# A change to a kernel

A Trainium2 kernel in Tile for eight cores. Each change is traced through the code before it is run; then its result is given, and at the end why.

## The reference

~~~python
import numpy as np
import jax
import jax.numpy as jnp
def _softmax(x, axis=-1):
    return jax.nn.softmax(x, axis=axis)
def _gelu(x):
    return jax.nn.gelu(x, approximate=True)
def _silu(x):
    return jax.nn.silu(x)
def _sigmoid(x):
    return jax.nn.sigmoid(x)
def _layernorm(x, axis=-1, eps=1e-05):
    m = jnp.mean(x, axis=axis, keepdims=True)
    v = jnp.var(x, axis=axis, keepdims=True)
    return (x - m) / jnp.sqrt(v + eps)
def _scatter_add(tgt, idx, src, axis=0):
    return tgt.at[idx].add(src)
def _segment_sum(src, seg, n):
    return jax.ops.segment_sum(src, seg, n)
kernel_name = 'mk_adj_resnorm_d1_adj_r2_423bc6'
def setup_float32(seed: int=0):
    np.random.seed(seed)
    _w = jnp.asarray
    def _rec_inputs():
        import jax
        import jax.numpy as jnp
        _gk = jax.random.key(0)
        x = -0.0001538 + 1 * jax.random.normal(jax.random.fold_in(_gk, 1), (16, 512, 384), jnp.float32)
        _a = jax.random.bernoulli(jax.random.fold_in(_gk, 2), 0.0078125, (16, 512, 512))
        _a = jnp.logical_or(_a, jnp.swapaxes(_a, -1, -2))
        _a = jnp.logical_or(_a, jnp.eye(512, dtype=bool))
        _af = _a.astype(jnp.float32)
        _af = _af * jax.random.uniform(jax.random.fold_in(_gk, 3), (16, 512, 512), jnp.float32, 0.05, 5.06092)
        adj = _af
        return (x, adj)
    x, adj = _rec_inputs()
    def _L0_gnn_setup():
        import jax, jax.numpy as jnp
        import numpy as np
        D_MODEL = 384
        NHEADS = 8
        D_FF = 1536
        B, N = (8, 512)
        EPS = 1e-06
        def _rmsnorm(x, alpha, gamma):
            x = x * jax.lax.rsqrt(jnp.mean(x * x, axis=-1, keepdims=True) + EPS)
            return alpha * x + gamma
        key = jax.random.key(0)
        ks = jax.random.split(key, 10)
        d, f = (D_MODEL, D_FF)
        s = 1.0 / np.sqrt(d)
        inp = {'x': jax.random.normal(ks[0], (B, N, d), dtype=jnp.float32), 'attn_bias': jax.random.normal(ks[1], (B, N, N), dtype=jnp.float32), 'wq': jax.random.normal(ks[2], (d, d), dtype=jnp.float32) * s, 'bq': jnp.zeros((d,), jnp.float32), 'wk': jax.random.normal(ks[3], (d, d), dtype=jnp.float32) * s, 'bk': jnp.zeros((d,), jnp.float32), 'wv': jax.random.normal(ks[4], (d, d), dtype=jnp.float32) * s, 'bv': jnp.zeros((d,), jnp.float32), 'wo': jax.random.normal(ks[5], (d, d), dtype=jnp.float32) * s, 'bo': jnp.zeros((d,), jnp.float32), 'w1': jax.random.normal(ks[6], (d, f), dtype=jnp.float32) * s, 'b1': jnp.zeros((f,), jnp.float32), 'w2': jax.random.normal(ks[7], (f, d), dtype=jnp.float32) * (1.0 / np.sqrt(f)), 'b2': jnp.zeros((d,), jnp.float32), 'alpha1': jnp.ones((d,), jnp.float32), 'gamma1': jnp.ones((d,), jnp.float32), 'alpha2': jnp.ones((d,), jnp.float32), 'gamma2': jnp.ones((d,), jnp.float32)}
        return inp
    _L0_gnn_all = _L0_gnn_setup()
    _L0_gnn_in = {k: v for k, v in _L0_gnn_all.items() if k in ('wq', 'bq', 'wk', 'bk', 'wv', 'bv', 'wo', 'bo', 'w1', 'b1', 'w2', 'b2', 'alpha1', 'gamma1', 'alpha2', 'gamma2')}
    del _L0_gnn_all
    return {'x': x, 'adj': adj, 'L0_gnn_wq': _L0_gnn_in['wq'], 'L0_gnn_bq': _L0_gnn_in['bq'], 'L0_gnn_wk': _L0_gnn_in['wk'], 'L0_gnn_bk': _L0_gnn_in['bk'], 'L0_gnn_wv': _L0_gnn_in['wv'], 'L0_gnn_bv': _L0_gnn_in['bv'], 'L0_gnn_wo': _L0_gnn_in['wo'], 'L0_gnn_bo': _L0_gnn_in['bo'], 'L0_gnn_w1': _L0_gnn_in['w1'], 'L0_gnn_b1': _L0_gnn_in['b1'], 'L0_gnn_w2': _L0_gnn_in['w2'], 'L0_gnn_b2': _L0_gnn_in['b2'], 'L0_gnn_alpha1': _L0_gnn_in['alpha1'], 'L0_gnn_gamma1': _L0_gnn_in['gamma1'], 'L0_gnn_alpha2': _L0_gnn_in['alpha2'], 'L0_gnn_gamma2': _L0_gnn_in['gamma2']}
def reference_float32(x, adj, L0_gnn_wq, L0_gnn_bq, L0_gnn_wk, L0_gnn_bk, L0_gnn_wv, L0_gnn_bv, L0_gnn_wo, L0_gnn_bo, L0_gnn_w1, L0_gnn_b1, L0_gnn_w2, L0_gnn_b2, L0_gnn_alpha1, L0_gnn_gamma1, L0_gnn_alpha2, L0_gnn_gamma2):
    import jax
    import jax.numpy as jnp
    def _L0_gnn_ref(x, attn_bias, wq, bq, wk, bk, wv, bv, wo, bo, w1, b1, w2, b2, alpha1, gamma1, alpha2, gamma2):
        import jax, jax.numpy as jnp
        import numpy as np
        D_MODEL = 384
        NHEADS = 8
        D_FF = 1536
        B, N = (8, 512)
        EPS = 1e-06
        def _rmsnorm(x, alpha, gamma):
            x = x * jax.lax.rsqrt(jnp.mean(x * x, axis=-1, keepdims=True) + EPS)
            return alpha * x + gamma
        b, n, d = x.shape
        h = NHEADS
        dh = d // h
        scaling = dh ** (-0.5)
        def split_heads(t):
            return t.reshape(b, n, h, dh).transpose(0, 2, 1, 3)
        q = split_heads(x @ wq + bq)
        k = split_heads(x @ wk + bk)
        v = split_heads(x @ wv + bv)
        scores = jnp.einsum('bhqd,bhkd->bhqk', q, k) * scaling
        scores = scores + attn_bias[:, None, :, :]
        attn = jax.nn.softmax(scores, axis=-1)
        ctx = jnp.einsum('bhij,bhjd->bhid', attn, v)
        ctx = ctx.transpose(0, 2, 1, 3).reshape(b, n, d)
        attn_out = ctx @ wo + bo
        x = _rmsnorm(x + attn_out, alpha1, gamma1)
        ff = jax.nn.silu(x @ w1 + b1) @ w2 + b2
        x = _rmsnorm(x + ff, alpha2, gamma2)
        return x
    x = _layernorm(x + _L0_gnn_ref(x, adj, L0_gnn_wq, L0_gnn_bq, L0_gnn_wk, L0_gnn_bk, L0_gnn_wv, L0_gnn_bv, L0_gnn_wo, L0_gnn_bo, L0_gnn_w1, L0_gnn_b1, L0_gnn_w2, L0_gnn_b2, L0_gnn_alpha1, L0_gnn_gamma1, L0_gnn_alpha2, L0_gnn_gamma2), axis=-1)
    return x
_drawn_inputs = setup_float32
def setup_float32(seed=0):
    import zlib
    import numpy as np
    out = dict(_drawn_inputs(seed))
    spreads = {'L0_gnn_bq': (0.0, 0.8),
     'L0_gnn_bk': (0.0, 0.8),
     'L0_gnn_bv': (0.0, 0.1),
     'L0_gnn_bo': (0.0, 0.1),
     'L0_gnn_b1': (0.0, 0.34),
     'L0_gnn_b2': (0.0, 0.1),
     'L0_gnn_alpha1': (1.0, 0.2),
     'L0_gnn_gamma1': (1.0, 0.2),
     'L0_gnn_alpha2': (1.0, 0.2),
     'L0_gnn_gamma2': (1.0, 0.2)}
    factors = {}
    for name, (base, spread) in spreads.items():
        noise = np.random.default_rng([zlib.crc32(name.encode()), seed]).standard_normal(out[name].shape)
        drawn = base * np.exp(spread * noise) if base else spread * noise
        out[name] = jnp.asarray(drawn.astype(out[name].dtype))
    for name, factor in factors.items():
        out[name] = (out[name] * factor).astype(out[name].dtype)
    return out
def setup_inputs():
    return {k: jnp.asarray(v).astype(jnp.bfloat16) for k, v in setup_float32(0).items()}
def reference(**inputs):
    out = reference_float32(**{k: v.astype(jnp.float32) for k, v in inputs.items()})
    return jax.tree.map(lambda v: v.astype(jnp.bfloat16), out)
~~~

## The kernel

This version passes the check below.

~~~python
from concourse import mybir
from concourse.libnrt import PhysicalAddress, get_dma_mask_from_physical, logical_to_physical_core_id
from concourse.masks import make_identity
AF = mybir.ActivationFunctionType
ALU = mybir.AluOpType
BF = mybir.dt.bfloat16
F32 = mybir.dt.float32
ET = mybir.EngineType
NB = 2
N = 512
D = 384
H = 8
DH = 48
F = 1536
KC = D // 128
FB = F // 128
TB = N // 128
EPS = 1e-6
LN_EPS = 1e-5
SCALE = DH ** -0.5
P = "L0_gnn_"
def input_shard_spec():
    c = ("core_a", "core_b", "hbm")
    return {"x": (c, None, None), "adj": (c, None, None)}
def _phys(logical, node):
    return logical_to_physical_core_id(logical, node, trn_type="TRN2")
class Kernel:
    def __init__(self, tc, ins, out):
        self.tc, self.nc, self.ins, self.out = tc, tc.nc, ins, out
    def mm(self, name):
        return self.ps.tile([128, 512], F32, name=name, tag="mm", bufs=3)
    def mmb(self, name):
        return self.ps.tile([128, 512], BF, name=name, tag="mm", bufs=3)
    def load_inputs(self):
        nc, ins, c = self.nc, self.ins, self.const
        self.x = [c.tile([128, TB, D], BF, name=f"x{b}") for b in range(NB)]
        self.adj = [c.tile([128, TB, N], BF, name=f"adj{b}") for b in range(NB)]
        self.ident = c.tile([128, 128], BF, name="ident")
        warm = c.tile([128, N], BF, name="warm")
        nc.vector.memset(warm[:], 0.0)
        make_identity(nc, self.ident[:])
        q = nc.sync
        def lx(b):
            q.dma_start(out=self.x[b][:], in_=ins["x"][b].rearrange("(j p) d -> p j d", p=128))
        def la(b):
            q.dma_start(out=self.adj[b][:], in_=ins["adj"][b].rearrange("(j p) k -> p j k", p=128))
        def lw(name, kc, n, pool=None, **kw):
            t = (c if pool is None else pool).tile([128, kc, n], BF, name=name, **kw)
            q.dma_start(out=t[:], in_=ins[P + name].rearrange("(c p) n -> p c n", p=128))
            return t
        lx(0)
        wq0 = lw("wq", KC, D, self.act, tag="hT", bufs=2)
        wk0 = lw("wk", KC, D, self.act, tag="hT", bufs=2)
        rows = c.tile([32, 128], BF, name="rows")
        nc.vector.memset(rows[:], 0.0)
        a = nc.scalar
        for i, nm in enumerate(("bq", "bk")):
            a.dma_start(
                out=rows[4 * i:4 * i + 4, :].rearrange("r (s e) -> r s e", s=2)[:, :, 0:DH],
                in_=ins[P + nm].rearrange("(r s e) -> r s e", s=2, e=DH),
            )
        a.dma_start(out=rows[8:20, :], in_=ins[P + "b1"].rearrange("(r e) -> r e", e=128))
        for i, nm in enumerate(("alpha1", "gamma1", "bv")):
            a.dma_start(out=rows[20 + 3 * i:23 + 3 * i, :], in_=ins[P + nm].rearrange("(r e) -> r e", e=128))
        la(0)
        self.wv = lw("wv", KC, D)
        self.wo = lw("wo", KC, D)
        bc = {}
        for nm in ("bo", "gamma2", "alpha1", "gamma1", "b2", "alpha2"):
            bc[nm] = c.tile([128, D], BF, name=nm + "_bc")
        self.bc = bc
        def lbc(*nms):
            for nm in nms:
                q.dma_start(out=bc[nm][:], in_=ins[P + nm][:].partition_broadcast(128))
        lbc("bo")
        lx(1)
        la(1)
        lbc("gamma2", "alpha1", "gamma1", "b2", "alpha2")
        self.w1 = lw("w1", KC, F)
        self.w2 = lw("w2", FB, D)
        wp = self.mm("warm_ps")
        for _ in range(9):
            nc.tensor.matmul(wp[:], lhsT=warm[:, 0:128], rhs=warm[:], start=True, stop=True)
        self.wq = c.tile([128, KC, H, 64], BF, name="wqp")
        self.wk = c.tile([128, KC, H, 64], BF, name="wkp")
        nc.vector.memset(self.wq[:, :, :, DH:64], 0.0)
        nc.vector.memset(self.wk[:, :, :, DH:64], 0.0)
        for src, dst in ((wq0, self.wq), (wk0, self.wk)):
            nc.vector.tensor_copy(dst[:, :, :, 0:DH], src[:].rearrange("p c (h e) -> p c h e", e=DH))
        pr = self.mmb("rows_ps")
        nc.tensor.transpose(pr[:, 0:32], rows[:], self.ident[0:32, 0:32])
        self.cols = c.tile([128, 32], F32, name="cols")
        nc.vector.tensor_copy(self.cols[:], pr[:, 0:32])
        self.bvc = c.tile([128, KC], BF, name="bvc")
        nc.vector.tensor_copy(self.bvc[:], pr[:, 26:29])
        self.nhalf = c.tile([128, TB], F32, name="nhalf")
        nc.vector.memset(self.nhalf[:], -0.5)
    def consts2(self):
        nc, c, bc = self.nc, self.const, self.bc
        cp = self.mm("cb_ps")
        for k in range(KC):
            nc.tensor.matmul(cp[:, 0:D], lhsT=self.bvc[:, k:k + 1].to_broadcast([128, 128]), rhs=self.wo[:, k, :], start=k == 0, stop=k == KC - 1)
        cb = c.tile([128, D], BF, name="cb")
        nc.vector.tensor_add(cb[:], cp[:, 0:D], bc["bo"][:])
        self.g1b2 = c.tile([128, D], BF, name="g1b2")
        self.xr, self.xg = [], []
        for b in range(NB):
            xr = c.tile([128, TB, D], BF, name=f"xr{b}")
            for t in range(TB):
                nc.gpsimd.tensor_add(xr[:, t], self.x[b][:, t], cb[:])
            self.xr.append(xr)
        nc.gpsimd.tensor_add(self.g1b2[:], bc["gamma1"][:], bc["b2"][:])
        for b in range(NB):
            for t in range(TB):
                nc.gpsimd.tensor_add(self.x[b][:, t], self.x[b][:, t], bc["gamma2"][:])
            self.xg.append(self.x[b])
    def qkv(self, b):
        nc = self.nc
        xT = self.act.tile([128, KC, N], BF, name="xT", tag="T", bufs=2)
        for c in range(KC):
            p = self.mmb("xT_ps")
            for j in range(TB):
                nc.tensor.transpose(p[:, j * 128:(j + 1) * 128], self.x[b][:, j, c * 128:(c + 1) * 128], self.ident[:])
            nc.vector.tensor_copy(xT[:, c, :], p[:])
        qT = self.act.tile([128, H // 2, N], BF, name="qT", bufs=2)
        kT = self.act.tile([128, H // 2, N], BF, name="kT", bufs=2)
        expA = self.act.tile([128, TB, N], BF, name="expA", bufs=2)
        va = self.act.tile([128, TB, H, DH + 1], BF, name="va", bufs=2)
        nc.gpsimd.memset(va[:, :, :, DH:DH + 1], 1.0)
        def proj(hp, w, dst, col, eng):
            p = self.mm("qk_ps")
            for c in range(KC):
                nc.tensor.matmul(p[:], lhsT=w[:, c, 2 * hp:2 * hp + 2, :].rearrange("p h e -> p (h e)"), rhs=xT[:, c, :], start=c == 0, stop=c == KC - 1)
            bias = self.cols[:, col + hp:col + hp + 1]
            if eng is nc.scalar:
                nc.scalar.activation(dst[:, hp, :], p[:], AF.Identity, bias=bias)
            else:
                nc.vector.tensor_scalar_add(dst[:, hp, :], p[:], bias)
        def adjt(kb):
            p = self.mmb("adjT_ps")
            for j in range(TB):
                nc.tensor.transpose(p[:, j * 128:(j + 1) * 128], self.adj[b][:, j, kb * 128:(kb + 1) * 128], self.ident[:])
            nc.scalar.activation(expA[:, kb, :], p[:], AF.Exp)
        def v(t):
            p = self.mm("v_ps")
            for c in range(KC):
                nc.tensor.matmul(p[:, 0:D], lhsT=xT[:, c, t * 128:(t + 1) * 128], rhs=self.wv[:, c, :], start=c == 0, stop=c == KC - 1)
            nc.vector.tensor_copy(va[:, t, :, 0:DH], p[:, 0:D].rearrange("p (h e) -> p h e", e=DH))
        for hp in range(H // 2):
            proj(hp, self.wq, qT, 0, nc.vector)
            proj(hp, self.wk, kT, 4, nc.scalar if b == 0 else nc.vector)
            adjt(hp)
            v(hp)
        return qT, kT, expA, va
    def attn(self, b, st, hp, ctx):
        nc = self.nc
        qT, kT, expA, va = st
        Ps = []
        for kb in range(TB):
            s = self.ps.tile([128, 2, 512], F32, name="s", tag="s", bufs=2)
            for hh in range(2):
                r = slice(64 * hh, 64 * hh + DH)
                nc.tensor.matmul(s[:, hh, :], lhsT=kT[r, hp, kb * 128:(kb + 1) * 128], rhs=qT[r, hp, :], start=True, stop=True)
            e = self.act.tile([128, 2, N], BF, name="e", bufs=4)
            nc.scalar.activation(e[:], s[:], AF.Exp, scale=SCALE)
            pt = self.act.tile([128, 2, N], BF, name="pt", bufs=8)
            nc.vector.tensor_mul(pt[:], e[:], expA[:, kb:kb + 1, :].to_broadcast([128, 2, N]))
            Ps.append(pt)
        pv = self.ps.tile([128, 2, TB, DH + 1], F32, name="pv", tag="pv", bufs=1)
        for hh in range(2):
            for t in range(TB):
                for kb in range(TB):
                    nc.tensor.matmul(pv[:, hh, t, :], lhsT=Ps[kb][:, hh, t * 128:(t + 1) * 128], rhs=va[:, kb, 2 * hp + hh, :], start=kb == 0, stop=kb == TB - 1)
        rz = self.sm.tile([128, 2, TB], F32, name="rz", bufs=2)
        nc.vector.reciprocal(rz[:], pv[:, :, :, DH])
        for hh in range(2):
            h = 2 * hp + hh
            nc.vector.tensor_mul(ctx[:, :, h * DH:(h + 1) * DH], pv[:, hh, :, 0:DH], rz[:, hh, :].unsqueeze(2).to_broadcast([128, TB, DH]))
    def rstd(self, ss, n, scale, eps, name):
        nc = self.nc
        v = self.sm.tile([128, TB], F32, name=name + "v", bufs=2)
        o = self.sm.tile([128, TB], F32, name=name + "o", bufs=2)
        nc.vector.tensor_scalar(out=v[:, 0:n], in0=ss, scalar1=scale, scalar2=eps, op0=ALU.mult, op1=ALU.add)
        nc.gpsimd.tensor_tensor(out=o[:, 0:n], in0=v[:, 0:n], in1=self.nhalf[:, 0:n], op=ALU.pow)
        return o
    def phase2a(self, b, ctx):
        nc = self.nc
        ctxT = self.act.tile([128, KC, N], BF, name="ctxT", tag="T", bufs=2)
        for c in range(KC):
            p = self.mmb("ctxT_ps")
            for t in range(TB):
                nc.tensor.transpose(p[:, t * 128:(t + 1) * 128], ctx[:, t, c * 128:(c + 1) * 128], self.ident[:])
            nc.vector.tensor_copy(ctxT[:, c, :], p[:])
        r = self.act.tile([128, TB, D], BF, name="r", bufs=1)
        xh = r
        u = self.act.tile([128, TB, D], BF, name="u", bufs=2)
        ss = self.sm.tile([128, TB], F32, name="ss", bufs=2)
        junk = self.act.tile([128, D], BF, name="junk", tag="junk2", bufs=1)
        for t in range(TB):
            p = self.mm("wo_ps")
            for c in range(KC):
                nc.tensor.matmul(p[:, 0:D], lhsT=ctxT[:, c, t * 128:(t + 1) * 128], rhs=self.wo[:, c, :], start=c == 0, stop=c == KC - 1)
            nc.vector.tensor_add(r[:, t], p[:, 0:D], self.xr[b][:, t])
            nc.scalar.activation(junk[:], r[:, t], AF.Square, accum_out=ss[:, t:t + 1])
        rs = self.rstd(ss[:], TB, 1.0 / D, EPS, "rs1")
        for t in range(TB):
            nc.vector.tensor_scalar_mul(xh[:, t], r[:, t], rs[:, t:t + 1])
        x1T = self.act.tile([128, KC, N], BF, name="x1T", tag="T", bufs=2)
        for c in range(KC):
            p = self.mmb("x1T_ps")
            for t in range(TB):
                nc.tensor.transpose(p[:, t * 128:(t + 1) * 128], xh[:, t, c * 128:(c + 1) * 128], self.ident[:])
            nc.vector.tensor_scalar(out=x1T[:, c, :], in0=p[:], scalar1=self.cols[:, 20 + c:21 + c], scalar2=self.cols[:, 23 + c:24 + c], op0=ALU.mult, op1=ALU.add)
        for t in range(TB):
            nc.gpsimd.tensor_mul(u[:, t], xh[:, t], self.bc["alpha1"][:])
            nc.gpsimd.tensor_add(u[:, t], u[:, t], self.g1b2[:])
        return x1T, u
    def ffn1(self, b, x1T):
        nc = self.nc
        hT = self.act.tile([128, FB, N], BF, name="hT", bufs=2)
        for f in range(FB):
            p = self.mm("f1_ps")
            for c in range(KC):
                nc.tensor.matmul(p[:], lhsT=self.w1[:, c, f * 128:(f + 1) * 128], rhs=x1T[:, c, :], start=c == 0, stop=c == KC - 1)
            nc.scalar.activation(hT[:, f, :], p[:], AF.Silu, bias=self.cols[:, 8 + f:9 + f])
        return hT
    def phase2b(self, b, hT, u, y, ts=range(TB)):
        nc = self.nc
        junk = self.act.tile([128, D], BF, name="junk2", bufs=1)
        for t in ts:
            p = self.mm("f2_ps")
            for f in range(FB):
                nc.tensor.matmul(p[:, 0:D], lhsT=hT[:, f, t * 128:(t + 1) * 128], rhs=self.w2[:, f, :], start=f == 0, stop=f == FB - 1)
            r2 = self.act.tile([128, D], BF, name="r2", bufs=2)
            nc.vector.tensor_add(r2[:], p[:, 0:D], u[:, t])
            ss = self.sm.tile([128, 1], F32, name="ss2", bufs=2)
            nc.scalar.activation(junk[:], r2[:], AF.Square, accum_out=ss[:])
            rs = self.rstd(ss[:], 1, 1.0 / D, EPS, "rs2")
            y0 = self.act.tile([128, D], BF, name="y0", bufs=2)
            nc.vector.scalar_tensor_tensor(out=y0[:], in0=r2[:], scalar=rs[:, 0:1], in1=self.bc["alpha2"][:], op0=ALU.mult, op1=ALU.mult)
            nc.vector.tensor_add(y0[:], y0[:], self.xg[b][:, t])
            st = self.sm.tile([128, 6], F32, name="st", bufs=2)
            mv = self.sm.tile([128, 2], F32, name="mv", bufs=2)
            nc.vector.bn_stats(out=st[:], in_=y0[:])
            nc.vector.bn_aggr(out=mv[:], in_=st[:])
            rs3 = self.rstd(mv[:, 1:2], 1, 1.0, LN_EPS, "rs3")
            nc.vector.tensor_scalar(out=y[:, t], in0=y0[:], scalar1=mv[:, 0:1], scalar2=rs3[:, 0:1], op0=ALU.subtract, op1=ALU.mult)
def kernel(tc, ins, outs):
    nc = tc.nc
    out = outs[0]
    pieces = [(0, 0, TB)] + [(1, t, t + 1) for t in range(TB)]
    with (
        tc.sbuf_pool(name="const", bufs=1) as const,
        tc.sbuf_pool(name="act", bufs=1) as act,
        tc.sbuf_pool(name="sm", bufs=1) as sm,
        tc.psum_pool(name="ps", bufs=1) as ps,
    ):
        k = Kernel(tc, ins, out)
        k.const, k.act, k.sm, k.ps = const, act, sm, ps
        pid = nc.sync.partition_id()
        y = [const.tile([128, e - s, D], BF, name=f"y{i}") for i, (b, s, e) in enumerate(pieces)]
        rx = [const.tile([128, 7, e - s, D], BF, name=f"rx{i}") for i, (b, s, e) in enumerate(pieces)]
        yb = [y[0], None]
        k.load_inputs()
        st0 = k.qkv(0)
        ctx = [act.tile([128, TB, D], BF, name=f"ctx{b}") for b in range(NB)]
        for hp in range(4):
            k.attn(0, st0, hp, ctx[0])
        st1 = k.qkv(1)
        k.consts2()
        for hp in range(4):
            k.attn(1, st1, hp, ctx[1])
        x1T0, u0 = k.phase2a(0, ctx[0])
        h0 = k.ffn1(0, x1T0)
        x1T1, u1 = k.phase2a(1, ctx[1])
        class Y1:
            def __getitem__(self, key):
                return y[1 + key[1]][:, 0]
        with tc.collective(replica_groups=[list(range(8))], shared_outs=[t[:] for t in rx], sems=5) as cc:
            def send(i, first=False):
                for arm in tc.SwitchCoreId([ET.Pool], n=256):
                    r = arm.logical % 8
                    base = arm.logical - r
                    if r == 0:
                        if first:
                            cc.wait_entry_barrier(synchronizes=[t[:] for t in rx])
                        continue
                    dp = _phys(base, arm.node_id_4)
                    pa = PhysicalAddress.from_phys(dp)
                    mask = get_dma_mask_from_physical(arm.pa.phys, dp)
                    cc.remote_dma(rx[i][:, r - 1], y[i][:], remote_sem=cc.sems[i], pid=pa.pnc, routing_id=pa.rid, dma_engine_mask=mask)
            k.phase2b(0, h0, u0, y[0])
            send(0, first=True)
            h1 = k.ffn1(1, x1T1)
            for t in range(TB):
                k.phase2b(1, h1, u1, Y1(), [t])
                send(1 + t)
            for arm in tc.SwitchCoreId([ET.Pool], n=256):
                if arm.logical % 8:
                    continue
                inc = sum(
                    get_dma_mask_from_physical(_phys(arm.logical + s, arm.node_id_4), arm.pa.phys).bit_count()
                    for s in range(1, 8)
                )
                for i in range(len(pieces)):
                    cc.wait_inc(cc.sems[i], inc, acquire=[rx[i][:]])
        for kk in tc.Switch({ET.SP: pid}, n=8):
            if kk:
                continue
            for i, (b, s, e) in enumerate(pieces):
                o = [out[NB * r + b].rearrange("(j p) d -> p j d", p=128)[:, s:e] for r in range(8)]
                nc.sync.dma_start(out=o[0], in_=y[i][:])
                for r in range(1, 8):
                    nc.sync.dma_start(out=o[r], in_=rx[i][:, r - 1])
~~~

## The check

Each version is built for the chip and then run in the instruction-level simulator with its race detector on. The run must end, and the outputs must be finite and agree with the reference within bounds. A version can fail by a data race, a semaphore race, a deadlock, NaN or inf, wrong values, a read of memory that it has not written, or a refusal by the build. The simulator fills memory that was never written with NaN and refuses most reads of bytes that still belong to an earlier tile. Tile gives a tile its slot at its first write; tiles of one tag take their slots in the order in which the code first writes them, while other ready work may be reordered; a deadlock over slots is found when the kernel is built.

## Change 1, to the kernel above

~~~diff
--- before.py
+++ after.py
@@ -1,3 +1,4 @@
+from contextlib import ExitStack
 from concourse import mybir
 from concourse.libnrt import PhysicalAddress, get_dma_mask_from_physical, logical_to_physical_core_id
 from concourse.masks import make_identity
@@ -34,7 +35,7 @@
     def load_inputs(self):
         nc, ins, c = self.nc, self.ins, self.const
         self.x = [c.tile([128, TB, D], BF, name=f"x{b}") for b in range(NB)]
-        self.adj = [c.tile([128, TB, N], BF, name=f"adj{b}") for b in range(NB)]
+        self.adj = [self.att.tile([128, TB, N], BF, name=f"adj{b}") for b in range(NB)]
         self.ident = c.tile([128, 128], BF, name="ident")
         warm = c.tile([128, N], BF, name="warm")
         nc.vector.memset(warm[:], 0.0)
@@ -122,10 +123,10 @@
             for j in range(TB):
                 nc.tensor.transpose(p[:, j * 128:(j + 1) * 128], self.x[b][:, j, c * 128:(c + 1) * 128], self.ident[:])
             nc.vector.tensor_copy(xT[:, c, :], p[:])
-        qT = self.act.tile([128, H // 2, N], BF, name="qT", bufs=2)
-        kT = self.act.tile([128, H // 2, N], BF, name="kT", bufs=2)
-        expA = self.act.tile([128, TB, N], BF, name="expA", bufs=2)
-        va = self.act.tile([128, TB, H, DH + 1], BF, name="va", bufs=2)
+        qT = self.att.tile([128, H // 2, N], BF, name="qT", bufs=2)
+        kT = self.att.tile([128, H // 2, N], BF, name="kT", bufs=2)
+        expA = self.att.tile([128, TB, N], BF, name="expA", bufs=2)
+        va = self.att.tile([128, TB, H, DH + 1], BF, name="va", bufs=2)
         nc.gpsimd.memset(va[:, :, :, DH:DH + 1], 1.0)
         def proj(hp, w, dst, col, eng):
             p = self.mm("qk_ps")
@@ -161,10 +162,11 @@
             for hh in range(2):
                 r = slice(64 * hh, 64 * hh + DH)
                 nc.tensor.matmul(s[:, hh, :], lhsT=kT[r, hp, kb * 128:(kb + 1) * 128], rhs=qT[r, hp, :], start=True, stop=True)
-            e = self.act.tile([128, 2, N], BF, name="e", bufs=4)
+            e = self.att.tile([128, 2, N], BF, name="e", bufs=6)
             nc.scalar.activation(e[:], s[:], AF.Exp, scale=SCALE)
-            pt = self.act.tile([128, 2, N], BF, name="pt", bufs=8)
-            nc.vector.tensor_mul(pt[:], e[:], expA[:, kb:kb + 1, :].to_broadcast([128, 2, N]))
+            pt = self.att.tile([128, 2, N], BF, name="pt", bufs=10)
+            eng = nc.gpsimd if kb == 1 and hp % 2 == 0 else nc.vector
+            eng.tensor_mul(pt[:], e[:], expA[:, kb:kb + 1, :].to_broadcast([128, 2, N]))
             Ps.append(pt)
         pv = self.ps.tile([128, 2, TB, DH + 1], F32, name="pv", tag="pv", bufs=1)
         for hh in range(2):
@@ -191,9 +193,8 @@
             for t in range(TB):
                 nc.tensor.transpose(p[:, t * 128:(t + 1) * 128], ctx[:, t, c * 128:(c + 1) * 128], self.ident[:])
             nc.vector.tensor_copy(ctxT[:, c, :], p[:])
-        r = self.act.tile([128, TB, D], BF, name="r", bufs=1)
+        r = self.act.tile([128, TB, D], BF, name="r", bufs=2)
         xh = r
-        u = self.act.tile([128, TB, D], BF, name="u", bufs=2)
         ss = self.sm.tile([128, TB], F32, name="ss", bufs=2)
         junk = self.act.tile([128, D], BF, name="junk", tag="junk2", bufs=1)
         for t in range(TB):
@@ -211,10 +212,14 @@
             for t in range(TB):
                 nc.tensor.transpose(p[:, t * 128:(t + 1) * 128], xh[:, t, c * 128:(c + 1) * 128], self.ident[:])
             nc.vector.tensor_scalar(out=x1T[:, c, :], in0=p[:], scalar1=self.cols[:, 20 + c:21 + c], scalar2=self.cols[:, 23 + c:24 + c], op0=ALU.mult, op1=ALU.add)
+        return x1T, xh
+    def resid(self, xh):
+        nc = self.nc
+        u = self.act.tile([128, TB, D], BF, name="u", bufs=2)
         for t in range(TB):
             nc.gpsimd.tensor_mul(u[:, t], xh[:, t], self.bc["alpha1"][:])
             nc.gpsimd.tensor_add(u[:, t], u[:, t], self.g1b2[:])
-        return x1T, u
+        return u
     def ffn1(self, b, x1T):
         nc = self.nc
         hT = self.act.tile([128, FB, N], BF, name="hT", bufs=2)
@@ -254,25 +259,32 @@
         tc.sbuf_pool(name="act", bufs=1) as act,
         tc.sbuf_pool(name="sm", bufs=1) as sm,
         tc.psum_pool(name="ps", bufs=1) as ps,
+        ExitStack() as stack,
     ):
         k = Kernel(tc, ins, out)
         k.const, k.act, k.sm, k.ps = const, act, sm, ps
         pid = nc.sync.partition_id()
         y = [const.tile([128, e - s, D], BF, name=f"y{i}") for i, (b, s, e) in enumerate(pieces)]
-        rx = [const.tile([128, 7, e - s, D], BF, name=f"rx{i}") for i, (b, s, e) in enumerate(pieces)]
-        yb = [y[0], None]
+        attpool = tc.sbuf_pool(name="att", bufs=1)
+        k.att = attpool.__enter__()
         k.load_inputs()
         st0 = k.qkv(0)
         ctx = [act.tile([128, TB, D], BF, name=f"ctx{b}") for b in range(NB)]
+        k.consts2()
         for hp in range(4):
             k.attn(0, st0, hp, ctx[0])
         st1 = k.qkv(1)
-        k.consts2()
-        for hp in range(4):
-            k.attn(1, st1, hp, ctx[1])
-        x1T0, u0 = k.phase2a(0, ctx[0])
+        k.attn(1, st1, 0, ctx[1])
+        k.attn(1, st1, 1, ctx[1])
+        x1T0, xh0 = k.phase2a(0, ctx[0])
+        k.attn(1, st1, 2, ctx[1])
+        k.attn(1, st1, 3, ctx[1])
         h0 = k.ffn1(0, x1T0)
-        x1T1, u1 = k.phase2a(1, ctx[1])
+        x1T1, xh1 = k.phase2a(1, ctx[1])
+        u0 = k.resid(xh0)
+        attpool.__exit__(None, None, None)
+        rxpool = stack.enter_context(tc.sbuf_pool(name="rxp", bufs=1))
+        rx = [rxpool.tile([128, 7, e - s, D], BF, name=f"rx{i}") for i, (b, s, e) in enumerate(pieces)]
         class Y1:
             def __getitem__(self, key):
                 return y[1 + key[1]][:, 0]
@@ -292,6 +304,7 @@
             k.phase2b(0, h0, u0, y[0])
             send(0, first=True)
             h1 = k.ffn1(1, x1T1)
+            u1 = k.resid(xh1)
             for t in range(TB):
                 k.phase2b(1, h1, u1, Y1(), [t])
                 send(1 + t)
~~~

### Trace

1. Hunks in diff order.
 - `ExitStack` is imported.
 - `adj` moves from pool `const` to a new pool `att`.
 - `qT`, `kT`, `expA` and `va` move from `act` to `att`, with bufs still 2.
 - `e` goes from 4 to 6 bufs and `pt` from 8 to 10, both in `att`. The product for `kb == 1` on even `hp` runs on `nc.gpsimd`.
 - `r` goes to bufs=2. The `u` computation leaves `phase2a` and becomes `resid`; `phase2a` returns `x1T, xh`.
 - In `kernel`, `att` is opened by hand, `rx` leaves `const`, `yb` is dropped, and `consts2` moves ahead of `attn(0, ...)`. `phase2a(0)` moves between heads of `attn(1)`, and `resid(xh0)` comes before `attpool.__exit__`. `rx` is then allocated in pool `rxp`.
 - `u1 = k.resid(xh1)` follows `ffn1(1, ...)`.

2. Pool nesting and names. `k.att` is set before `load_inputs`, which is the first user of `self.att`. Pools open in the order const, act, sm, ps, att. `att` closes before `rxp` opens, and `rxp` hangs on `stack`, the last item of the `with`, so it closes first. The nesting is last in, first out. `yb` was assigned only and read nowhere. These points close.

3. Space, per partition.
 - `att` holds adj 8192, qT, kT and expA 3 x 8192 = 24576, va 2 x 3136 = 6272, e 6 x 2048 = 12288, and pt 10 x 2048 = 20480. That is 71808 bytes.
 - `act` keeps T 6144, hT 24576, ctx 6144, r 6144, u 6144, junk2 768, r2 1536 and y0 1536. That is 52992 bytes.
 - `const` without adj and rx is about 55.5 thousand bytes (w1 and w2 18432, x 6144, xr 6144, y 6144, wqp and wkp 6144, wv and wo 4608, bc 4608, the rest small).
 - The peak is near 180 thousand bytes, well under the roughly 208 KiB that the Trainium skill's SBUF page gives as usable. Afterwards `rx` needs 7 x 8 x 768 = 43008 bytes, less than the 71808 that `att` gave back. No space refusal follows.

4. The Pool product. `e` is bf16 in SBUF, `expA[:, kb:kb + 1, :]` is bf16 in SBUF, and `pt` is SBUF. The Trainium skill's GPSIMD page bars only PSUM and allows elementwise work, at lower speed. Each Q7 core works on its own 16 partitions, and both operands and the output cover the same 128. PE reads `pt` behind a semaphore that Tile generates. It closes as legal.

5. Slots of `e` and `pt`. One `attn` call writes four `pt` tiles, and PE reads all of them into `pv`. With 10 slots, tile 11 (head pair 2, kb 2) waits for tile 1 (head pair 0, kb 0), whose readers are the PV matmuls of head pair 0, issued two head pairs earlier. No cycle appears. The 6 `e` slots are freed by the multiply, on either engine.

6. Tag `T`, bufs=2. The first writes come in the order xT0, xT1, ctxT0, x1T0, ctxT1, x1T1. ctxT0 takes xT0's slot, and x1T0 takes xT1's, free after `qkv(1)`. ctxT1 takes ctxT0's, free after the wo matmuls of batch 0. x1T1 waits for x1T0's readers in `ffn1(0)`, which the code places before `phase2a(1)`. This closes without a cycle. Tag `hT` still sees wq0, wk0, h0, h1; h0 and h1 follow the copies into `wqp` and `wkp`.

7. `r` and `u`. xh0 lives until `resid(xh0)`, which comes after `phase2a(1)` has written the second `r`. Does one slot block the other? With bufs=2 each batch has its own, so no. u0 is produced before `phase2b(0)` and u1 before the `phase2b(1)` loop, and both read `g1b2`, written in `consts2`. On Pool, `resid(xh1)` follows `send(0)`; core 0 waits there at the entry barrier, and nothing before that wait depends on u1. It closes.

8. `consts2` before `attn(0)`: which sources must exist? `self.bvc`, `self.wo` and the `bc` tiles are all written in `load_inputs`. `xr` reads `self.x[b]` for both batches, and `lx(1)` has been traced. So no unwritten bytes are read.

9. The other effect of that move: does anything read `self.x` later expecting the original values? `consts2` contains `for b in range(NB):` with `nc.gpsimd.tensor_add(self.x[b][:, t], self.x[b][:, t], bc["gamma2"][:])`. It overwrites x in place, for b = 0 and b = 1 and t = 0..3.
 - For b = 0 the reader `self.x[b][:, j, c * 128:(c + 1) * 128]` in `qkv(0)` is traced before `consts2`. Tile orders the write after that read, so batch 0's transposes see the raw x.
 - For b = 1 the new order is `qkv(0)`, `consts2()`, four `attn(0)` calls, then `st1 = k.qkv(1)`. The in-place adds on `self.x[1]` are traced before the transposes in `qkv(1)`, so Tile makes those transposes wait for the adds, a read after write. The trace order is the data order, and scheduling cannot move the read ahead of the write.
 - Trip c = 0, j = 0 of `qkv(1)` therefore transposes `x[1][:, 0, 0:128] + gamma2[0:128]`; the last trip, c = 2, j = 3, is altered the same way. Formerly `consts2` stood after `st1 = k.qkv(1)` and the read came first.

10. Size of that error. `gamma2` is drawn as `1.0 * exp(0.2 * noise)`, so every element is near 1, while x has unit spread. q, k and v of batch 1 become `(x + gamma2) @ w + b`. With weights of spread 1/sqrt(384), each projected column shifts by a constant of spread about 1. Softmax weights sum to one, so the v shift passes whole into `ctx`, and `wo` carries a shift of order 1 into `x + attn_out`. The key shift is common to all keys and drops out of softmax, but the query shift changes the scores. RMS normalisation does not remove a column-dependent shift. Half of every core's output is affected, finite but far outside bf16 rounding.
 The residuals stay right: `xr` is taken before the add, and `xg` is meant to hold x + gamma2.

11. `rx` over the former `att` bytes. Remote writes land on core 0 where `pt` or `adj` stood. Could a peer write while core 0 still reads those bytes? `cc.wait_entry_barrier(synchronizes=[t[:] for t in rx])` names all five tiles on core 0, and `shared_outs` lists them too. How `remote_dma` waits for a peer's readiness lies in code that is not printed, so no race can be set down from the shown lines. The semaphore counts in `wait_inc` are unchanged.

12. Weighing. Pools, slots, space, Pool legality and the exchange show no certain fault. The overwritten `x[1]` is certain on every schedule and every core, is properly ordered and therefore raises no race, and leaves finite numbers. The forecast is that the run ends and the comparison rejects the odd batch of each core. The remaining doubt is the reused `rx` space, which could be met earlier as a race.

Verdict before the run: it gives wrong values (chance of passing: 3 in 100).

### Result

The version gave wrong values.

~~~text
AssertionError: relative error 2.661836e-01 > 2e-2
assert 0.2661836095604605 < 0.02
~~~

## Trying a fix

Step 9 found this fault: `consts2` adds `gamma2` into `self.x[1]` before `qkv(1)` transposes it. The 2.661836e-01 against 2e-2 is the finite error of step 10. Only the in-place adds must follow `qkv(1)`; the rest of `consts2` may stay early.

~~~diff
--- before.py
+++ after.py
@@ -112,4 +112,6 @@
             self.xr.append(xr)
         nc.gpsimd.tensor_add(self.g1b2[:], bc["gamma1"][:], bc["b2"][:])
+    def add_gamma2(self):
+        nc, bc = self.nc, self.bc
         for b in range(NB):
             for t in range(TB):
@@ -275,4 +277,5 @@
             k.attn(0, st0, hp, ctx[0])
         st1 = k.qkv(1)
+        k.add_gamma2()
         k.attn(1, st1, 0, ctx[1])
         k.attn(1, st1, 1, ctx[1])
~~~

The adds now come after both batches' transposes in code order, so Tile makes the writes wait for those reads. `xr` is still taken from raw x, and `xg` is filled before `phase2b`. No tile, slot or semaphore count is added. The remaining risk is a race over the bytes that `rx` takes from `att`; it weighs little. Chance of passing: 92 in 100.

The patched version passed the check.

The pass confirms that the in-place adds were the fault, and the check reported no race over the `rx` bytes; the patched version was not run on a chip. The patch cures: `qkv(1)` reads raw x again, while `xr` and `g1b2` stay early. What it gives up is the early place of the `gamma2` adds, batch 0's included. Only the adds into `self.x[1]` had to follow `qkv(1)`; those into `self.x[0]` already followed `qkv(0)` and could have stayed in `consts2`. Writing x + gamma2 into a tile of its own would also mend it, for more space.

## Why change 1 failed

Outside a `tile_critical` section, and unless the kernel removes the dependency, Tile keeps the traced order between conflicting accesses to one tile, so an in-place write traced ahead of a read is a correct dependency and not a race. The rule comes from the code and Tile's dependencies. Before the change, `st1 = k.qkv(1)` stood ahead of `k.consts2()`, and that call order alone protected the raw x. A chip executing the same ordered program would compute the same wrong projections (not run).

The trace in hindsight. The trace's forecast was right, and step 9 decided it. Recounted: `att` 71808, `act` 52992 and `rx` 43008 bytes, as written in step 3. Step 10's size is an estimate; the run gives one relative error for the output, not a share per batch. Step 11 rested on unprinted code of `remote_dma`. The patched version keeps the same `rx` placement and passed, so that doubt is settled for the check only. Step 4's Pool product also passes there.

To carry over. When a helper that updates a buffer in place is moved earlier, list, for each loop index, every access to that buffer between the helper's new place and its old one; dependency tracking preserves the new order and cannot tell that the reader wanted the old contents.
